# Layer 2 midpoint: the PSUM evacuation of seven product tiles is shared between ScalarE and VectorE, with a new semaphore `moved`

A Trainium2 kernel in raw Bass, reviewed for correctness before it was run.

## The reference

~~~python
import numpy as np
import jax
import jax.numpy as jnp
def _softmax(x, axis=-1):
    return jax.nn.softmax(x, axis=axis)
def _gelu(x):
    return jax.nn.gelu(x, approximate=True)
def _silu(x):
    return jax.nn.silu(x)
def _sigmoid(x):
    return jax.nn.sigmoid(x)
def _layernorm(x, axis=-1, eps=1e-5):
    m = jnp.mean(x, axis=axis, keepdims=True)
    v = jnp.var(x, axis=axis, keepdims=True)
    return (x - m) / jnp.sqrt(v + eps)
def _scatter_add(tgt, idx, src, axis=0):
    return tgt.at[idx].add(src)
def _segment_sum(src, seg, n):
    return jax.ops.segment_sum(src, seg, n)
kernel_name = 'mk_adj_preln_d4_adj_512_a4b08d'
def setup_inputs(seed: int = 0):
    np.random.seed(seed)
    _w = jnp.asarray
    def _rec_inputs():
        import jax
        import jax.numpy as jnp
        _gk = jax.random.key(seed)
        x = -0.0005207 + 1.001 * jax.random.normal(jax.random.fold_in(_gk, 1), (2708, 512), jnp.float32)
        _w = (1.0 + jnp.arange(2708, dtype=jnp.float32)) ** -0.5
        _w = _w / _w.mean()
        _pij = jnp.clip(0.0014771 * _w[:, None] * _w[None, :], 0.0, 1.0)
        _a = jax.random.uniform(jax.random.fold_in(_gk, 2), (2708, 2708)) < _pij
        _af = _a.astype(jnp.float32)
        adj = _af
        return x, adj
    x, adj = _rec_inputs()
    def _L0_gnn_setup():
        import jax, jax.numpy as jnp
        import numpy as np
        ALPHA = 0.2
        NEG_INF = -1000000000000.0
        key = jax.random.key(seed)
        k1, k2, k3, k4, k5 = jax.random.split(key, 5)
        N, F = (4096, 512)
        inp = jax.random.normal(k1, (N, F), dtype=jnp.float32)
        adj = jax.random.randint(k2, (N, N), 0, 2).astype(jnp.float32)
        W = jax.random.normal(k3, (F, F), dtype=jnp.float32) * (1.414 / np.sqrt(F))
        a = jax.random.normal(k4, (2 * F, 1), dtype=jnp.float32) * 0.05
        wtrans = jax.random.normal(k5, (2 * F, F), dtype=jnp.float32) * (1.414 / np.sqrt(1.5 * F))
        return {'inp': inp, 'adj': adj, 'W': W, 'a': a, 'wtrans': wtrans}
    _L0_gnn_all = _L0_gnn_setup()
    _L0_gnn_in = {k: v for k, v in _L0_gnn_all.items() if k in ('W', 'a', 'wtrans', )}
    del _L0_gnn_all
    def _L1_gnn_setup():
        import jax, jax.numpy as jnp
        import numpy as np
        N, IN_DIM, OUT_DIM, NHEAD = (4096, 512, 64, 8)
        LK_ALPHA = 0.2
        EPS = 1e-06
        NEG_FILL = -32768.0
        key = jax.random.key(seed)
        kx, kw, ka1, ka2, kg = jax.random.split(key, 5)
        x = jax.random.normal(kx, (N, IN_DIM), dtype=jnp.float32)
        lim_w = 1.414 * np.sqrt(6.0 / (IN_DIM + OUT_DIM * NHEAD))
        W = jax.random.uniform(kw, (IN_DIM, OUT_DIM * NHEAD), minval=-lim_w, maxval=lim_w, dtype=jnp.float32)
        lim_a = 1.414 * np.sqrt(6.0 / (OUT_DIM + NHEAD))
        a1 = jax.random.uniform(ka1, (OUT_DIM, NHEAD), minval=-lim_a, maxval=lim_a, dtype=jnp.float32)
        a2 = jax.random.uniform(ka2, (OUT_DIM, NHEAD), minval=-lim_a, maxval=lim_a, dtype=jnp.float32)
        adj = (jax.random.uniform(kg, (N, N)) < 0.05).astype(jnp.float32)
        adj = jnp.maximum(adj, jnp.eye(N, dtype=jnp.float32))
        graph = adj
        mask = adj.astype(bool)
        a_ln = jnp.ones((OUT_DIM,), dtype=jnp.float32)
        b_ln = jnp.zeros((OUT_DIM,), dtype=jnp.float32)
        return {'x': x, 'graph': graph, 'mask': mask, 'W': W, 'a1': a1, 'a2': a2, 'a_ln': a_ln, 'b_ln': b_ln}
    _L1_gnn_all = _L1_gnn_setup()
    _L1_gnn_in = {k: v for k, v in _L1_gnn_all.items() if k in ('W', 'a1', 'a2', 'a_ln', 'b_ln', )}
    del _L1_gnn_all
    def _L2_gnn_setup():
        import jax, jax.numpy as jnp
        import numpy as np
        KAPPA = -1.0
        EPS = 1e-10
        N, D_IN, D_OUT = (8192, 512, 512)
        def _artan_k(x):
            sc = np.sqrt(-KAPPA)
            return jnp.arctanh(jnp.clip(sc * x, -1.0 + 1e-07, 1.0 - 1e-07)) / sc
        def _tan_k(x):
            sc = np.sqrt(-KAPPA)
            return jnp.tanh(sc * x) / sc
        def _clamp_abs(x, eps=EPS):
            return jnp.where(x >= 0, 1.0, -1.0) * jnp.maximum(jnp.abs(x), eps)
        def _norm(x):
            return jnp.sqrt(jnp.maximum(jnp.sum(x * x, axis=-1, keepdims=True), EPS * EPS))
        def mobius_matvec(W, x):
            x_norm = _norm(x)
            mx = x @ W
            mx_norm = _norm(mx)
            res = _tan_k(mx_norm / x_norm * _artan_k(x_norm)) * (mx / mx_norm)
            return jnp.where(mx_norm <= EPS, 0.0, res)
        def mobius_scalar_mul(r, x):
            x_norm = _norm(x)
            return _tan_k(r * _artan_k(x_norm)) * (x / x_norm)
        def weighted_midpoint_lincomb(A, X):
            gamma = jnp.maximum(2.0 / (1.0 + KAPPA * jnp.sum(X * X, axis=-1, keepdims=True)), 1e-15)
            denom = _clamp_abs(A @ (gamma - 1.0))
            nom = A @ (gamma * X)
            two_mean = nom / denom
            sq = jnp.sum(two_mean * two_mean, axis=-1, keepdims=True)
            a_mean = two_mean / (1.0 + jnp.sqrt(jnp.maximum(1.0 + KAPPA * sq, EPS)))
            alpha = jnp.sum(A, axis=-1, keepdims=True)
            return mobius_scalar_mul(alpha, a_mean)
        def logmap0(x):
            xn = _norm(x)
            return _artan_k(xn) * x / xn
        def expmap0(u):
            un = _norm(u)
            return _tan_k(un) * u / un
        key = jax.random.key(seed)
        k1, k2, k3 = jax.random.split(key, 3)
        X = jax.random.normal(k1, (N, D_IN), dtype=jnp.float32) * 0.001
        A_hat = jax.random.uniform(k2, (N, N), dtype=jnp.float32) / N
        W = jax.random.normal(k3, (D_IN, D_OUT), dtype=jnp.float32) * 0.01
        return {'X': X, 'A_hat': A_hat, 'W': W}
    _L2_gnn_all = _L2_gnn_setup()
    _L2_gnn_in = {k: v for k, v in _L2_gnn_all.items() if k in ('W', )}
    del _L2_gnn_all
    def _L3_gnn_setup():
        import jax, jax.numpy as jnp
        import numpy as np
        N = 8192
        D_IN = 512
        D_OUT = 512
        NEG_BIG = -9000000000000000.0
        key = jax.random.key(seed)
        kx, ka, kw, kb, kn, ke = jax.random.split(key, 6)
        x = jax.random.normal(kx, (N, D_IN), dtype=jnp.float32)
        adj = (jax.random.uniform(ka, (N, N)) > 0.9).astype(jnp.float32)
        stdv = 1.0 / np.sqrt(D_OUT)
        weight = jax.random.uniform(kw, (D_IN, D_OUT), minval=-stdv, maxval=stdv, dtype=jnp.float32)
        bias = jax.random.uniform(kb, (D_OUT,), minval=-stdv, maxval=stdv, dtype=jnp.float32)
        node_w = jax.random.uniform(kn, (D_IN, 1), minval=-1.0, maxval=1.0, dtype=jnp.float32)
        stdv_e = 1.0 / np.sqrt(D_IN)
        edge_w = jax.random.uniform(ke, (D_IN, D_IN), minval=-stdv_e, maxval=stdv_e, dtype=jnp.float32)
        return {'x': x, 'adj': adj, 'weight': weight, 'bias': bias, 'node_w': node_w, 'edge_w': edge_w}
    _L3_gnn_all = _L3_gnn_setup()
    _L3_gnn_in = {k: v for k, v in _L3_gnn_all.items() if k in ('weight', 'bias', 'node_w', 'edge_w', )}
    del _L3_gnn_all
    return {
        "x": x,
        "adj": adj,
        "L0_gnn_W": _L0_gnn_in["W"],
        "L0_gnn_a": _L0_gnn_in["a"],
        "L0_gnn_wtrans": _L0_gnn_in["wtrans"],
        "L1_gnn_W": _L1_gnn_in["W"],
        "L1_gnn_a1": _L1_gnn_in["a1"],
        "L1_gnn_a2": _L1_gnn_in["a2"],
        "L1_gnn_a_ln": _L1_gnn_in["a_ln"],
        "L1_gnn_b_ln": _L1_gnn_in["b_ln"],
        "L2_gnn_W": _L2_gnn_in["W"],
        "L3_gnn_weight": _L3_gnn_in["weight"],
        "L3_gnn_bias": _L3_gnn_in["bias"],
        "L3_gnn_node_w": _L3_gnn_in["node_w"],
        "L3_gnn_edge_w": _L3_gnn_in["edge_w"],
    }
def reference(x, adj, L0_gnn_W, L0_gnn_a, L0_gnn_wtrans, L1_gnn_W, L1_gnn_a1, L1_gnn_a2, L1_gnn_a_ln, L1_gnn_b_ln, L2_gnn_W, L3_gnn_weight, L3_gnn_bias, L3_gnn_node_w, L3_gnn_edge_w):
    import jax
    import jax.numpy as jnp
    def _L0_gnn_ref(inp, adj, W, a, wtrans):
        import jax, jax.numpy as jnp
        import numpy as np
        ALPHA = 0.2
        NEG_INF = -1000000000000.0
        F_out = W.shape[1]
        h = inp @ W
        Wh1 = h @ a[:F_out, :]
        Wh2 = h @ a[F_out:, :]
        e = jax.nn.leaky_relu(Wh1 + Wh2.T, ALPHA)
        mask = adj > 0
        attention = jax.nn.softmax(jnp.where(mask, e, NEG_INF), axis=1)
        negative_attention = -jax.nn.softmax(jnp.where(mask, -e, NEG_INF), axis=1)
        h_prime = attention @ inp
        h_prime_negative = negative_attention @ inp
        h_prime_double = jnp.concatenate([h_prime, h_prime_negative], axis=1)
        new_h_prime = h_prime_double @ wtrans
        return jax.nn.elu(new_h_prime)
    def _L1_gnn_ref(x, graph, mask, W, a1, a2, a_ln, b_ln):
        import jax, jax.numpy as jnp
        import numpy as np
        N, IN_DIM, OUT_DIM, NHEAD = (4096, 512, 64, 8)
        LK_ALPHA = 0.2
        EPS = 1e-06
        NEG_FILL = -32768.0
        n = x.shape[0]
        nX = (x @ W).reshape(n, NHEAD, OUT_DIM).transpose(1, 0, 2)
        mean = nX.mean(-1, keepdims=True)
        std = jnp.std(nX, axis=-1, ddof=1, keepdims=True)
        nX = a_ln * (nX - mean) / (std + EPS) + b_ln
        at1 = jnp.einsum('kno,ok->kn', nX, a1)[:, :, None]
        at2 = jnp.einsum('kno,ok->kn', nX, a2)[:, :, None]
        kg = at1 + at2.transpose(0, 2, 1)
        kg = jax.nn.leaky_relu(kg, negative_slope=LK_ALPHA)
        kg = kg * graph[None, :, :]
        mg = jnp.where(mask[None, :, :], kg, NEG_FILL)
        attention = jax.nn.softmax(mg, axis=-1)
        y = attention @ nX + nX
        y = y.transpose(1, 0, 2).reshape(n, NHEAD * OUT_DIM)
        return jax.nn.elu(y)
    def _L2_gnn_ref(X, A_hat, W):
        import jax, jax.numpy as jnp
        import numpy as np
        KAPPA = -1.0
        EPS = 1e-10
        N, D_IN, D_OUT = (8192, 512, 512)
        def _artan_k(x):
            sc = np.sqrt(-KAPPA)
            return jnp.arctanh(jnp.clip(sc * x, -1.0 + 1e-07, 1.0 - 1e-07)) / sc
        def _tan_k(x):
            sc = np.sqrt(-KAPPA)
            return jnp.tanh(sc * x) / sc
        def _clamp_abs(x, eps=EPS):
            return jnp.where(x >= 0, 1.0, -1.0) * jnp.maximum(jnp.abs(x), eps)
        def _norm(x):
            return jnp.sqrt(jnp.maximum(jnp.sum(x * x, axis=-1, keepdims=True), EPS * EPS))
        def mobius_matvec(W, x):
            x_norm = _norm(x)
            mx = x @ W
            mx_norm = _norm(mx)
            res = _tan_k(mx_norm / x_norm * _artan_k(x_norm)) * (mx / mx_norm)
            return jnp.where(mx_norm <= EPS, 0.0, res)
        def mobius_scalar_mul(r, x):
            x_norm = _norm(x)
            return _tan_k(r * _artan_k(x_norm)) * (x / x_norm)
        def weighted_midpoint_lincomb(A, X):
            gamma = jnp.maximum(2.0 / (1.0 + KAPPA * jnp.sum(X * X, axis=-1, keepdims=True)), 1e-15)
            denom = _clamp_abs(A @ (gamma - 1.0))
            nom = A @ (gamma * X)
            two_mean = nom / denom
            sq = jnp.sum(two_mean * two_mean, axis=-1, keepdims=True)
            a_mean = two_mean / (1.0 + jnp.sqrt(jnp.maximum(1.0 + KAPPA * sq, EPS)))
            alpha = jnp.sum(A, axis=-1, keepdims=True)
            return mobius_scalar_mul(alpha, a_mean)
        def logmap0(x):
            xn = _norm(x)
            return _artan_k(xn) * x / xn
        def expmap0(u):
            un = _norm(u)
            return _tan_k(un) * u / un
        XW = mobius_matvec(W, X)
        AXW = weighted_midpoint_lincomb(A_hat, XW)
        return expmap0(jax.nn.relu(logmap0(AXW)))
    def _L3_gnn_ref(x, adj, weight, bias, node_w, edge_w):
        import jax, jax.numpy as jnp
        import numpy as np
        N = 8192
        D_IN = 512
        D_OUT = 512
        NEG_BIG = -9000000000000000.0
        node_att = jax.nn.softmax(x @ node_w, axis=0)
        h = x @ edge_w
        e = h @ h.T
        e = jnp.where(adj > 0, e, NEG_BIG)
        edge_att = jax.nn.softmax(e, axis=1)
        combined_att = node_att * edge_att
        support = x @ weight
        output = adj * combined_att @ support
        return output + bias
    h = jnp.maximum(_layernorm(x, axis=-1), 0.0)
    x = x + _L0_gnn_ref(h, adj, L0_gnn_W, L0_gnn_a, L0_gnn_wtrans)
    h = jnp.maximum(_layernorm(x, axis=-1), 0.0)
    x = x + _L1_gnn_ref(h, adj, adj, L1_gnn_W, L1_gnn_a1, L1_gnn_a2, L1_gnn_a_ln, L1_gnn_b_ln)
    h = jnp.maximum(_layernorm(x, axis=-1), 0.0)
    x = x + _L2_gnn_ref(h, adj, L2_gnn_W)
    h = jnp.maximum(_layernorm(x, axis=-1), 0.0)
    x = x + _L3_gnn_ref(h, adj, L3_gnn_weight, L3_gnn_bias, L3_gnn_node_w, L3_gnn_edge_w)
    return x
_drawn_inputs = setup_inputs
def setup_inputs(seed=0):
    import zlib
    import numpy as np
    out = dict(_drawn_inputs(seed))
    spreads = {'L1_gnn_a_ln': (1.0, 0.2), 'L1_gnn_b_ln': (0.0, 0.1)}
    factors = {'L2_gnn_W': 3.458,
     'L3_gnn_weight': 8.0,
     'L3_gnn_bias': 4.515,
     'L3_gnn_node_w': 8.0,
     'L3_gnn_edge_w': 8.0}
    for name, (base, spread) in spreads.items():
        noise = np.random.default_rng([zlib.crc32(name.encode()), seed]).standard_normal(out[name].shape)
        drawn = base * np.exp(spread * noise) if base else spread * noise
        out[name] = jnp.asarray(drawn.astype(out[name].dtype))
    for name, factor in factors.items():
        out[name] = (out[name] * factor).astype(out[name].dtype)
    return out
~~~

## The kernel before

This version passed the check below.

Parts that the change does not touch are left out, as marked.

~~~python
import math
from contextlib import ExitStack
import concourse.bass as bass
from concourse import mybir
F32 = mybir.dt.float32
F16 = mybir.dt.float16
BF16 = mybir.dt.bfloat16
F8 = mybir.dt.float8e5
U32 = mybir.dt.uint32
ALU = mybir.AluOpType
ACT = mybir.ActivationFunctionType
AXX = mybir.AxisListType.X
RMAX = bass.bass_isa.ReduceOp.max
RADD = bass.bass_isa.ReduceOp.add
P = 128
N = 2708
T = -(-N // P)
NP = T * P
LAST = N - (T - 1) * P
D = 512
KC = D // P
H = 8
DH = D // H
IB = T // 2
BW = 2 * P
BIG = 1e30
CLAMP = 1e28
WS = 64.0
XMAX = 1.0 - 2.0 ** -23
ATMAX = 8.317766
CHUNKS = [(0, 2), (2, 4), (6, 6), (12, 6), (18, 4)]
# ... lines 32 to 40 left out
class Kit:
    def __init__(self, nc, stack, prefix):
        self.nc, self.stack, self.prefix, self.semaphores = nc, stack, prefix, []
    def sb(self, name, shape, dt=F32, side=None):
        return self.stack.enter_context(self.nc.sbuf_tensor(f"{self.prefix}_{name}", [P] + list(shape), dt, side=side))
    def ps(self, name, shape, dt=F32):
        return self.stack.enter_context(self.nc.psum_tensor(f"{self.prefix}_{name}", [P] + list(shape), dt))
    def sems(self, names):
        made = [self.nc.alloc_semaphore(f"{self.prefix}_{n}") for n in names.split()]
# ... lines 50 to 211 left out
def prep0(nc, dram, keep):
    with ExitStack() as stack:
# ... lines 214 to 221 left out
        CA = D - DH
# ... lines 223 to 256 left out
        with nc.Block() as block:
# ... lines 258 to 380 left out
            def _(dve):
# ... lines 382 to 460 left out
                dve.wait_ge(cs_ready, 1)
                dve.tensor_scalar(cd[:], main[:, 0, D:2 * D], 1.0 / (WS * N), None, ALU.mult).then_inc(cd_made, 1)
                dve.wait_ge(cd_made, 1)
                dve.scalar_tensor_tensor(cd[:], main[:, 0, 0:D], 1.0 / (WS * N), cd[:], ALU.mult, ALU.subtract).then_inc(cd_made, 1)
        kit.close()
def attention0(nc, dram, keep):
    with ExitStack() as stack:
        kit = Kit(nc, stack, "m0")
        HJ, UNITS, TOP = T // 2, IB * T, 2.0 ** 15
        CA = D - DH
        RR, RS, RE, RM, RP = 2, 3, 2, 3, 5
# ... lines 472 to 482 left out
        COPIES = (0, 32, 64)
# ... lines 484 to 500 left out
        DEN_AT, EVACUATE_AT, ISO_AT, PLUS_AT, FINISH_AT = 1, (2, 4), (15, 16), 18, 20
        O_AT, ELU_AT, SIDE_O_AT, SIDE_AT = (1, 3), 17, 6, 8
# ... lines 503 to 841 left out
def prep1(nc, dram, keep):
    with ExitStack() as stack:
# ... lines 844 to 846 left out
        NX = D + 2 * H
# ... lines 848 to 850 left out
        CH = [(2, 2), (4, 2), (6, 6), (12, 6), (18, 4)]
# ... lines 852 to 875 left out
        with nc.Block() as block:
# ... lines 877 to 931 left out
            def _(act):
# ... lines 933 to 943 left out
                def finish(t, b):
                    act.wait_ge(prod_done, done(t))
                    act.wait_ge(c_stored[b], 8 * (t - b) + 16)
                    act.activation(c_out[:, b, :], main[:, b, :], ACT.Copy, scale=1 / WS).then_inc(c_made, 1)
                    act.activation(c[:, 0, ds(t, 1), 0:DH].rearrange("p o d -> p (o d)"), main[:, b, 0:DH], ACT.Copy, scale=1 / WS).then_inc(c_copied, 1)
                    act.wait_ge(ss_done, free(t))
                    act.activation(sq[:, b, :], main[:, b, :], ACT.Square, scale=1 / WS).then_inc(sq_made, 1)
                def weights_2(k):
                    act.wait_ge(w2_in, 16)
# ... lines 953 to 969 left out
            def _(pe):
# ... lines 971 to 977 left out
                def products(t, b):
                    pe.wait_ge(lo_done, done(t))
                    pe.wait_ge(sq_made, free(t))
                    if isinstance(t, int) and t == 1:
                        pe.wait_ge(iso_copied, 1)
                    split_product(pe, main[:, b, :], hT_hi[:, b], hT_lo[:, b], w_hi, w_lo, slice(0, D))
                    pe.wait_ge(dots_done, done(t - 1))
                    last = split_product(pe, small[:, b, 0:2 * H], hT_hi[:, b], hT_lo[:, b], w_hi, w_lo, slice(D, NX))
                    last.then_inc(prod_done, 1)
                pe.transpose(main[0:T, 1, 0:P], keep["iso"][:], keep["ident"][:]).then_inc(iso_turned, 1)
                pipeline(pe, (2, transpose), (1, products),
                         before=[(-1, lambda: pe.wait_ge(w_in, 32))])
# ... lines 990 to 998 left out
            def _(dve):
# ... lines 1000 to 1018 left out
                dve.wait_ge(iso_turned, 1)
                dve.tensor_copy(isoT[0:T, :], main[0:T, 1, 0:P], saturate=False).then_inc(iso_copied, 1)
                here = lambda n_c: dve.wait_ge(x_in[n_c], 16)
                def moments_of(t, b):
# ... lines 1023 to 1028 left out
                def shift_of(t, b):
                    if not (isinstance(t, int) and t < 2):
                        shift(dve, t, b, mv, std, rstd, nmr, h_ready, s, gate)
                pipeline(dve, (0, dots), (2, split), (5, moments_of), (4, shift_of), (0, sum_squares),
# ... lines 1033 to 1067 left out
YS = 4096.0
STEEP = 2.0 ** 80
LS = 2048.0
ISO_LOW, ISO, NEVER = 64, 96, 1e9
# ... lines 1072 to 1075 left out
def attention1(nc, dram, keep):
    with ExitStack() as stack:
        kit = Kit(nc, stack, "m1")
        NB, CJ = 2, 4
        CH = [(j0, min(CJ, T - j0)) for j0 in range(0, T, CJ)]
        NC, ALL = len(CH), H * NB
        RA, RB, RU, RC = 3, 3, 2, 3
        HT, WIDE = T // 2, T // 2 * P
        OWN = {1: (6,), 4: (18,)}
# ... lines 1085 to 1093 left out
        FIRST, LAST_G = 4, ALL - 1
        Y, Y_AT = T * P, (0, 2 * FIRST * D)
# ... lines 1096 to 1110 left out
        r, f2, d1, d2, nv = (keep[n] for n in ("r1", "f2", "d1", "d2", "nv"))
        c_in, y_out = (kit.sems(n) for n in ("c_in0 c_in1 c_in2", "y_out0 y_out1"))
        (set_up, scaled, column_made, row_made, yf_made, yhi_made, ylo_made, above_made, own_made, b_ready, c_ready, b_used, c_used,
         part_made, num_made, den_made, rden_made, yo_made, stretched, y_made, e_made, eone_made, ones_made, y_packed, column_copied, column_turned, spread_made) = kit.sems(
            "set_up scaled column_made row_made yf_made yhi_made ylo_made above_made own_made b_ready c_ready b_used c_used "
            "part_made num_made den_made rden_made yo_made stretched y_made e_made eone_made ones_made y_packed column_copied column_turned spread_made")
        (first_in, rx_made, rstats_made, rmv_made, rvar_made, rstd_made, rrstd_made, rnmr_made, rh_made) = kit.sems(
            "first_in rx_made rstats_made rmv_made rvar_made rstd_made rrstd_made rnmr_made rh_made")
        def acc_view(g):
# ... lines 1120 to 1135 left out
        def own_before(q):
            return sum(len(own(i)) for i in range(q + 1))
        with nc.Block() as block:
            @block.sync
# ... lines 1140 to 1543 left out
XS = 2.0 ** -10
EMIN = 2.0 ** -25
# ... lines 1546 to 1609 left out
def midpoint2(nc, dram, keep):
    with ExitStack() as stack:
        kit = Kit(nc, stack, "m2")
        HJ, EA = T // 2, 12
        FIRST, FD = 4, 2
        GROUPS = [(4, 2), (6, 2), (8, 6), (14, 8)]
        x_all, rel, at_pairs = keep["x_all"], keep["rel"], keep["at_first"]
        at = at_pairs[:].bitcast(F8)
        mx = rel
        h = kit.sb("h", [2, D])
        hT_hi, hT_lo = kit.sb("hT_hi", [2, KC, P], F16), kit.sb("hT_lo", [2, KC, P], F16)
# ... lines 1621 to 1625 left out
        NX = 2 * D + 1
# ... lines 1627 to 1631 left out
        ss, sm = keep["ss"], keep["sm"]
        tp = kit.ps("tp", [2, KC, P])
        main = kit.ps("main", [2, D])
        small = kit.ps("small", [2, 512])
        hi, lo = tp[:].rearrange("p b k c -> p b (k c)"), main
        xs_lo, factor = keep["xs_lo"], keep["factor"]
        xs_hi, gcol, CA = keep["xs_hi"][:, :, 0:D], keep["xs_hi"][:, :, D:D + 3], D - DH
        xs_narrow = keep["xs_hi"][:, :, CA:D + 3]
        DUOS = T // 2
        y_in, x_in = (kit.sems(" ".join(f"{n}{d}" for d in range(DUOS))) for n in ("y_in", "x_in"))
        at_in = kit.sems("at_in0 at_in1")
        (w2_in, x_made, stats_made, mv_made, var_made, std_made, rstd_made, nmr_made, h_ready, hsq_made,
         tp_ready, hi_ready, lo_made, mx_done, mx_made, msq_made, link2, asked2, answered2, co_made, xhi_made, diff_made, xs_made,
         g_made, g_ones) = kit.sems(
            "w2_in x_made stats_made mv_made var_made std_made rstd_made nmr_made h_ready hsq_made "
            "tp_ready hi_ready lo_made mx_done mx_made msq_made link2 asked2 answered2 co_made xhi_made diff_made xs_made "
            "g_made g_ones")
        (prod_done, half_used, low_made, nom_made, sm_made, acc_free, nsq_made, rel_made, rsq_made, ss_done, link, asked,
         answered, gate, w_in, w_hi_made, w_lo_made, x_packed, side_made, gate2) = kit.sems(
            "prod_done half_used low_made nom_made sm_made acc_free nsq_made rel_made rsq_made ss_done link asked "
            "answered gate w_in w_hi_made w_lo_made x_packed side_made gate2")
        x3_made, x3_stats, x3_mv, x3_var, x3_std, x3_rstd, x3_nmr, x3_h = kit.sems(
            "x3_made x3_stats x3_mv x3_var x3_std x3_rstd x3_nmr x3_h")
        early = slice(0, T - 4)
        batches = (slice(0, EA), slice(EA, T))
        x_t, y_t = tiles(dram["x1"]), tiles(dram["y1"])
        both = lambda d: slice(2 * d, 2 * d + 2)
        group_of = lambda t: [t0 <= t < t0 + n for t0, n in GROUPS].index(True)
        duos_of = lambda g: range(GROUPS[g][0] // 2, (GROUPS[g][0] + GROUPS[g][1]) // 2)
        X_AT = range(EA + 5, T)
        SETTLE_AT = (0, 1, 2, 3, 4, 6, 7, 8, 9)
        def h_of(t):
            return first_h(x_all, t) if t < FIRST else h[:, t % 2, :]
        def loop_blocks(eng, step, first, between, rows_of_x3):
            first()
            with eng.Fori(1, IB - 2) as ib:
                for q in range(2):
                    step(ib, q)
            between()
            for q in range(2):
                step(IB - 2, q)
            rows_of_x3()
            for q in range(2):
                step(IB - 1, q)
        with nc.Block() as block:
            @block.sync
            def _(sp):
                for ring in (acc_free, nom_made, rsq_made, ss_done):
                    sp.sem_inc(ring, 2)
                for i, part in enumerate((w2_hi, w2_lo)):
                    sp.dma_start(part, dram["w2s"][i]).then_inc(w2_in, 16)
                for d in range(FD, DUOS):
                    sp.dma_start(mx[:, both(d), :], y_t[:, both(d), :]).then_inc(y_in[d], 16)
                    if d < 2 * FD:
                        sp.wait_ge(tp_ready, 2 * (d - FD) + 2)
# ... lines 1687 to 1696 left out
                    sp.dma_start(at_pairs[:, half], dram["at8"][:, half * HJ:(half + 1) * HJ, ds(ib * P, P)]).then_inc(at_in[half], 16)
                load(1, 0)
                load(1, 1)
                sp.dma_start(xs_hi[32:32 + LAST, T - 1, :], xs_lo[0:LAST, T - 1, :]).then_inc(x_packed, 16)
                with sp.Fori(2, IB) as ib:
                    load(ib, 0)
                    load(ib, 1)
            @block.tensor
            def _(pe):
                def transpose(t):
                    if t >= FIRST:
                        pe.wait_ge(h_ready, t + 1 - FIRST)
                    if t >= 2:
                        pe.wait_ge(lo_made, t - 1)
                    for k in range(KC):
                        last = pe.transpose(tp[:, t % 2, k, :], h_of(t)[:, k * P:(k + 1) * P], keep["ident"][:])
                    last.then_inc(tp_ready, 1)
                def products(t):
                    pe.wait_ge(lo_made, t + 1)
                    if t >= 2:
                        pe.wait_ge(msq_made, t - 1)
                    split_product(pe, main[:, t % 2, :], hT_hi[:, t % 2], hT_lo[:, t % 2], w2_hi, w2_lo, slice(0, D)).then_inc(mx_done, 1)
                def first_block(j, q):
                    if j == 0:
                        pe.wait_ge(lo_made, T - 1 + q)
                        pe.wait_ge(msq_made, T - 1 + q)
                        pe.wait_ge(acc_free, free(q))
                    if j % HJ == 0 and q == 0:
                        pe.wait_ge(at_in[j // HJ], 16)
                    if q == 0:
                        pe.wait_ge(xs_made, j + 1)
                    if j in (0, EA):
                        pe.wait_ge(g_made, 1 if j < EA else 2)
                        pe.wait_ge(g_ones, 2)
                    a = at[:, j // HJ, j % HJ, q * P:(q + 1) * P]
                    ends = dict(start=(j == 0), stop=(j == T - 1))
                    pe.matmul(lo[:, q, :], a, xs_lo[:, j, :], **ends)
                    pe.matmul(hi[:, q, 0:CA], a, xs_hi[:, j, 0:CA], **ends)
                    last = pe.matmul(small[:, q, 0:DH + 3], a, xs_narrow[:, j, :], **ends)
                    if j == HJ - 1 and q == 1:
                        last.then_inc(half_used, 1)
                    if j == T - 1:
                        last.then_inc(prod_done, 1)
# ... lines 1740 to 1756 left out
                def first():
                    transpose(0)
                    for t in range(T):
# ... lines 1760 to 1763 left out
                        products(t)
                    order = [(j, q) for q in range(2) for j in range(EA)]
                    order += [(j, q) for j in range(EA, T - 4) for q in range(2)]
                    order += [(j, q) for q in range(2) for j in range(T - 4, T)]
                    for j, q in order:
# ... lines 1769 to 1774 left out
            def _(act):
                def root_of(g):
                    t0, n = GROUPS[g]
                    act.wait_ge(var_made, g + 1)
                    act.activation(std[:, t0:t0 + n], std[:, t0:t0 + n], ACT.Sqrt).then_inc(std_made, 1)
                def normalise(t):
                    act.wait_ge(nmr_made, group_of(t) + 1)
                    act.wait_ge(tp_ready, t - 1)
                    act.wait_ge(hsq_made, t - 1)
                    act.activation(h[:, t % 2, :], x_all[:, t, :], ACT.Relu, bias=nmr[:, t:t + 1], scale=rstd[:, t:t + 1]).then_inc(h_ready, 1)
                    act.wait_ge(h_ready, t + 1 - FIRST)
                    square(t)
                def square(t):
                    if 2 <= t < FIRST:
                        act.wait_ge(hsq_made, t - 1)
                    act.activation(sq[:, t % 2, 0, :], h_of(t), ACT.Square, accum_out=ssq[:, 0, t:t + 1]).then_inc(hsq_made, 1)
                def high(t):
                    act.wait_ge(tp_ready, t + 1)
                    if t >= 2:
                        act.wait_ge(mx_done, t - 1)
                    act.activation(hT_hi[:, t % 2], tp[:, t % 2], ACT.Copy).then_inc(hi_ready, 1)
                def finish(t):
                    act.wait_ge(mx_done, t + 1)
                    act.activation(mx[:, t, :], main[:, t % 2, :], ACT.Copy, scale=1 / WS).then_inc(mx_made, 1)
                    if t >= 2:
                        act.wait_ge(msq_made, t - 1)
                    act.activation(sq[:, t % 2, 1, :], main[:, t % 2, :], ACT.Square, scale=1 / WS,
                                   accum_out=ssq[:, 1, t:t + 1]).then_inc(msq_made, 1)
                questions = [question for of in batches for question in hyperbolic_questions(ssq[:, :, of], v[:, :, of])]
                def answer(n):
                    out, function, of, scale = questions[n]
                    act.wait_ge(asked2, n + 1)
                    act.activation(out, of, function, scale=scale).then_inc(answered2, 1)
                def tile(ib, q):
                    t = 2 * ib + q
                    act.wait_ge(prod_done, t + 1)
                    act.wait_ge(nom_made, free(t))
                    act.activation(lowp[:, q, :], lo[:, q, :], ACT.Copy, scale=1 / LS).then_inc(low_made, 1)
                    act.wait_ge(nom_made, done(t))
                    act.wait_ge(ss_done, free(t))
                    act.activation(sq[:, q, 0, :], nom[:, q, :], ACT.Square).then_inc(nsq_made, 1)
                    act.wait_ge(rel_made, t + 1)
                    act.activation(sq[:, q, 1, :], flat(rel[:, ds(t, 1), :]), ACT.Square).then_inc(rsq_made, 1)
                def first():
                    square(0)
# ... lines 1820 to 1822 left out
                    square(2)
                    square(3)
                    for t in range(T):
                        if t == 0:
                            high(2)
                            root_of(0)
                        if t == 2:
                            high(3)
                        for g in (1, 2, 3):
                            if t + 3 == GROUPS[g][0]:
                                root_of(g)
                        if FIRST <= t + 2 < T:
                            normalise(t + 2)
                        if FIRST <= t + 1 < T:
                            high(t + 1)
                        finish(t)
                        if t - EA in range(3):
                            answer(t - EA)
                    for n in range(3, 6):
                        answer(n)
                    act.wait_ge(co_made, 1)
                    for t in range(EA, T):
                        act.activation(xs_hi[:, t, :], mx[:, t, :], ACT.Copy, scale=v[:, 9, t:t + 1]).then_inc(xhi_made, 1)
                    for q in range(2):
                        tile(0, q)
                    act.wait_ge(w_in, 16)
                    act.activation(w3_hi[:, :, 0, D:D + 1], w[:, :, 2 * D:NX], ACT.Copy, scale=WS).then_inc(w_hi_made, 1)
                    for k in range(KC):
                        act.activation(w3_hi[:, k, :, 0:D], two(w, k), ACT.Copy, scale=WS).then_inc(w_hi_made, 1)
                def rows_of_x3():
                    act.wait_ge(x3_var, 1)
                    act.activation(std[:, 0:2], std[:, 0:2], ACT.Sqrt).then_inc(x3_std, 1)
                    act.wait_ge(x3_nmr, 1)
                    for t in range(2):
                        act.activation(rel[:, t, :], x_all[:, t, :], ACT.Relu, bias=nmr[:, t:t + 1], scale=rstd[:, t:t + 1]).then_inc(x3_h, 1)
                loop_blocks(act, tile, first, lambda: answers(act, asked, answered, factor_questions(ss[:, :, early], v[:, :, early])), rows_of_x3)
                act.wait_ge(x3_h, 2)
            @block.vector
            def _(dve):
                def residual(d):
                    dve.wait_ge(y_in[d], 16)
                    dve.wait_ge(x_in[d], 16)
                    dve.scalar_tensor_tensor(x_all[:, both(d), :], mx[:, both(d), :], -1.0, x_all[:, both(d), :],
                                             ALU.add, ALU.add).then_inc(x_made, 1)
                def moments_of(d):
# ... lines 1868 to 1894 left out
                def high_rows(t):
                    dve.tensor_scalar(xs_hi[:, t, :], mx[:, t, :], v[:, 9, t:t + 1], None, ALU.mult).then_inc(xhi_made, 1)
                def low_rows(t):
                    dve.wait_ge(xhi_made, t + 1)
                    dve.scalar_tensor_tensor(mx[:, t, :], mx[:, t, :], v[:, 9, t:t + 1], xs_hi[:, t, :],
                                             ALU.mult, ALU.subtract).then_inc(diff_made, 1)
                def scale_rows(t):
                    dve.wait_ge(diff_made, t + 1)
                    dve.tensor_scalar(xs_lo[:, t, :], mx[:, t, :], LS, None, ALU.mult).then_inc(xs_made, 1)
                def early_rows(t):
                    high_rows(t)
# ... lines 1906 to 1930 left out
                def first():
                    dve.memset(gcol[:, :, 2], 1.0).then_inc(g_ones, 1)
                    dve.wait_ge(g_ones, 1)
                    dve.memset(gcol[32:64, T - 1, 2:3], 0.0).then_inc(g_ones, 1)
                    split(0)
                    ch = Chain(dve, link2, asked2, answered2)
                    chains = [hyperbolic(ch, ssq[:, :, of], v[:, :, of], gcol[:, of]) for of in batches]
                    rows_made = 0
                    for t in range(T):
                        if t + 1 < T:
                            split(t + 1)
                        if t in SETTLE_AT:
                            settle(2 + SETTLE_AT.index(t))
                        for g in range(len(GROUPS)):
                            if t == SETTLE_AT[GROUPS[g][0] // 2 + GROUPS[g][1] // 2 - 3]:
                                variance(g)
                            if t == GROUPS[g][0] - 3:
                                shift_of(g)
                        if t == EA:
                            dve.wait_ge(msq_made, EA)
                            dve.wait_ge(hsq_made, EA)
                        if EA <= t < EA + 5 and next(chains[0], "made") == "made":
                            dve.sem_inc(g_made, 1)
                        if t in X_AT:
                            for _ in range(2):
                                early_rows(rows_made)
                                rows_made += 1
                    for t in range(rows_made, EA):
                        early_rows(t)
                    low_rows(EA - 1)
                    scale_rows(EA - 1)
                    dve.wait_ge(msq_made, T)
                    dve.wait_ge(hsq_made, T)
                    for _ in chains[1]:
                        pass
                    dve.sem_inc(co_made, 1)
                    dve.memset(gcol[32:64, T - 1, 0:2], 0.0).then_inc(g_made, 1)
                    for t in range(EA, T):
                        low_rows(t)
                        if t > EA:
                            scale_rows(t - 1)
                    scale_rows(T - 1)
                    for q in range(2):
                        tile(0, q)
                    dve.wait_ge(w_hi_made, 1)
# ... lines 1976 to 2000 left out
def prep3(nc, dram, keep):
    with ExitStack() as stack:
# ... lines 2003 to 2005 left out
        CA = D - DH
# ... lines 2007 to 2013 left out
        tp = kit.ps("tp", [2, KC, P])
        main = kit.ps("main", [2, D])
        edge = kit.ps("edge", [2, KC, P])
        small = kit.ps("small", [2, 512])
        s_hi, s_lo, e_hi, e_lo = (keep[n] for n in ("s_hi", "s_lo", "e_hi", "e_lo"))
        s = dict(zip("stats mv var std rstd nmr".split(), kit.sems("stats mv var std rstd nmr")))
        late_link, late_asked, late_answered = kit.sems("late_link late_asked late_answered")
        (gate, a0_in, a0_made, x_made, x_out, h_ready, tp_ready, hi_ready, lo_done, prod_done, s_hi_made, s_lo_done,
         e_hi_made, e_lo_done, nl_done) = kit.sems(
            "gate a0_in a0_made x_made x_out h_ready tp_ready hi_ready lo_done prod_done s_hi_made s_lo_done "
            "e_hi_made e_lo_done nl_done")
        with nc.Block() as block:
            @block.sync
            def _(sp):
                for ring in tuple(s.values()) + (lo_done, prod_done, s_lo_done, e_lo_done, nl_done, h_ready, x_made):
                    sp.sem_inc(ring, 2)
                for c, (t0, n) in enumerate(CHUNKS):
                    sp.wait_ge(x_made, t0 + n)
                    sp.dma_start(tiles(dram["x3"])[:, t0:t0 + n, :], x_all[:, t0:t0 + n, :]).then_inc(x_out, 16)
                    if c == 2:
                        sp.dma_start(a0, dram["adj"][0:P, 0:N]).then_inc(a0_in, 16)
                sp.wait_ge(x_out, 16 * len(CHUNKS))
            @block.scalar
            def _(act):
# ... lines 2038 to 2052 left out
                def finish(t, b):
                    act.wait_ge(prod_done, done(t))
                    act.activation(flat(s_hi[:, ds(t, 1), 0:CA]), main[:, b, 0:CA], ACT.Copy, scale=1 / WS)
                    act.wait_ge(nl_done, done(t))
                    act.activation(flat(s_hi[:, ds(t, 1), CA:D]), small[:, b, 0:DH], ACT.Copy, scale=1 / WS).then_inc(s_hi_made, 1)
# ... lines 2058 to 2071 left out
            def _(pe):
# ... lines 2073 to 2079 left out
                def products(t, b):
                    pe.wait_ge(lo_done, done(t))
                    pe.wait_ge(s_lo_done, free(t))
                    parted_product(pe, main[:, b, 0:CA], small[:, b, 0:DH + 1], hT_hi[:, b], hT_lo[:, b], w_hi[:, :, 0], w_lo[:, :, 0],
                                   slice(0, CA), slice(CA, D + 1))
                    pe.wait_ge(e_lo_done, free(t))
# ... lines 2086 to 2094 left out
            def _(dve):
# ... lines 2096 to 2116 left out
                def low(t, b):
                    dve.wait_ge(s_hi_made, t + 1)
                    dve.scalar_tensor_tensor(flat(s_lo[:, ds(t, 1), 0:CA]), main[:, b, 0:CA], 1 / WS, flat(s_hi[:, ds(t, 1), 0:CA]),
                                             ALU.mult, ALU.subtract)
                    dve.scalar_tensor_tensor(flat(s_lo[:, ds(t, 1), CA:D]), small[:, b, 0:DH], 1 / WS, flat(s_hi[:, ds(t, 1), CA:D]),
# ... lines 2122 to 2131 left out
def attention3(nc, dram, keep):
    with ExitStack() as stack:
        kit = Kit(nc, stack, "m3")
        CW, SB, RL, RX = 512, 3, 3, 3
        low = nc.dram_tensor("low3", (T, P, (T - 1) * P), F32).ap()
        rows = lambda t: LAST if t == T - 1 else P
        first = lambda t: t * P
        EC = [[(n0, min(CW, N - n0)) for n0 in range(first(t), N, CW)] for t in range(T)]
        BASE = [sum(len(EC[i]) for i in range(t)) for t in range(T + 1)]
        GROUPS = [[(g, min(8, T - g)) for g in range(t, T, 8)] for t in range(T)]
        GBASE = [sum(len(GROUPS[i]) for i in range(t)) for t in range(T + 1)]
# ... lines 2143 to 2148 left out
        mm, nmb = kit.sb("mm", [4, P]), kit.sb("nmb", [P])
        mx, nm, rs, co = kit.sb("mx", [2, 8]), kit.sb("nm", [2, 1]), kit.sb("rs", [2, 1]), kit.sb("co", [2, 1])
        x, bias = kit.sb("x", [RX, D]), kit.sb("bias", [D])
        valid, ne, one = kit.sb("valid", [T]), kit.sb("ne", [T]), kit.sb("one", [4, 1])
# ... lines 2153 to 2157 left out
        s_hi, s_lo, e_hi, e_lo, node, nl, am0 = (keep[n] for n in ("s_hi", "s_lo", "e_hi", "e_lo", "node", "nl", "am0"))
        x_in, l_in, l_out, out_done = (kit.sems(" ".join(f"{n}{i}" for i in range(r)))
                                       for n, r in (("x_in", RX), ("l_in", 2), ("l_out", RL), ("out_done", RX)))
        (bias_in, a_in, at_in, am_made, tail_made, sc_made, tt_made, sc_used, maxt_made, lm_made, nm_made, nmb_made, mb_made, sub_made,
         expu_made, hiu_made, expl_made, hil_made, lou_made, lol_made, t_hi, t_lo, wt_hi, wt_lo, rsum_made, added, tree,
         link, acc_made, part_made, fin_made, s_packed, v_in, v_link, node_link, m_made, m_all, z_made, z_all) = kit.sems(
            "bias_in a_in at_in am_made tail_made sc_made tt_made sc_used maxt_made lm_made nm_made nmb_made mb_made sub_made "
            "expu_made hiu_made expl_made hil_made lou_made lol_made t_hi t_lo wt_hi wt_lo rsum_made added tree "
# ... lines 2166 to 2170 left out
        CUT = (T - 1) * P
# ... lines 2172 to 2183 left out
        STORED = [(t, c) for t in range(T) for c in range(len(EC[t])) if pieces(t, c)]
        SLOT = {tc: i % RL for i, tc in enumerate(STORED)}
        def writes(slot, upto):
            return 16 * sum(len(pieces(*tc)) for tc in upto if SLOT[tc] == slot)
        def stored_until(t):
            return [tc for tc in STORED if tc[0] <= t]
        def earlier(t, c):
            return STORED[:STORED.index((t, c))]
        def after_chunk(t):
            last = max(len(EC[t + 1]) - 1, 0)
            if t == 0:
                return [2 + g for g in range(len(GROUPS[t]))]
            return [min(2 * g, last) for g in range(len(GROUPS[t]))]
        def lower(t):
            return em[:, t % 2, 0:t, 0:rows(t)]
# ... lines 2199 to 2217 left out
        TREE = [0, 1]
        for t in range(2, T):
            TREE.append(TREE[-1] + len(tree_steps(t)))
        with nc.Block() as block:
            @block.sync
            def _(sp):
# ... lines 2224 to 2239 left out
                def store_low(t, c):
                    if not pieces(t, c):
                        return
                    slot, n0 = SLOT[t, c], beyond(t, c)[0]
# ... lines 2244 to 2259 left out
                for r0, part in ((32, s_lo), (64, s_hi)):
                    sp.dma_start(s_hi[r0:r0 + LAST, T - 1, :], part[0:LAST, T - 1, :]).then_inc(s_packed, 16)
                for c in range(len(EC[0])):
                    store_low(0, c)
                load_mask(2)
                for t in range(T):
                    if t + 2 < T:
                        load_low(t + 2)
                    if t + 3 < T:
                        load_mask(t + 3)
                    for c in range(len(EC[t + 1]) if t + 1 < T else 0):
                        store_low(t + 1, c)
                    if t + 1 < T:
# ... lines 2273 to 2276 left out
                for i, out in enumerate(out_done):
                    sp.wait_ge(out, 16 * len(range(i, T, RX)))
            @block.gpsimd
            def _(pool):
# ... lines 2281 to 2286 left out
            def _(pe):
# ... lines 2288 to 2297 left out
                def transposes(t, g):
                    j0, nj = GROUPS[t][g]
                    r, q = rows(t), GBASE[t] + g
                    if g == 0:
                        pe.wait_ge(lou_made, t + 1)
                    for part, half, made, moved in ((w_hi, 0, t_hi, wt_hi), (w_lo, 1, t_lo, wt_lo)):
                        if q > 0:
                            pe.wait_ge(moved, q)
                        last = None
                        for j in range(nj if half == 0 else low_tiles(t, g)):
# ... lines 2308 to 2349 left out
                SPREAD_AT = 4
                for c in range(len(EC[0])):
                    chunk(0, c)
                pe.wait_ge(tail_made, 1)
                for t in range(T):
                    if t + 1 < T:
                        for c in range(len(EC[t + 1])):
                            chunk(t + 1, c)
                            for g, at_c in enumerate(after_chunk(t)):
# ... lines 2359 to 2368 left out
            def _(dve):
# ... lines 2370 to 2374 left out
                def upper(t, c):
# ... lines 2376 to 2384 left out
                    dve.tensor_tensor_reduce(emf[0:r, b, n0:n0 + n], sc[0:r, q % SB, 0:n], added_mask, 1.0, -3e38,
                                             ALU.add, ALU.max, mx[0:r, b, c + 1:c + 2]).then_inc(tt_made, 1)
                def move(t, g):
                    j0, nj = GROUPS[t][g]
# ... lines 2389 to 2415 left out
                def row_max(t):
# ... lines 2417 to 2419 left out
                    if t > 0:
                        dve.wait_ge(maxt_made, t)
                        dve.tensor_reduce(mx[0:r, b, 0:1], maxT[0:r, :], AXX, ALU.max).then_inc(lm_made, 1)
                        dve.wait_ge(lm_made, t)
                    dve.wait_ge(tt_made, BASE[t + 1])
                    dve.tensor_reduce(nm[0:r, b, :], mx[0:r, b, (0 if t > 0 else 1):1 + len(EC[t])], AXX, ALU.max, negate=True).then_inc(nm_made, 1)
                def row_copies(t):
                    r, b = rows(t), t % 2
# ... lines 2428 to 2481 left out
                dve.wait_ge(bias_in, 16)
                for c in range(len(EC[0])):
                    upper(0, c)
                    if c == 0:
# ... lines 2486 to 2492 left out
                for t in range(T):
                    if t + 1 < T:
                        for c in range(len(EC[t + 1])):
                            upper(t + 1, c)
                            for g, at_c in enumerate(after_chunk(t)):
# ... lines 2498 to 2518 left out
            def _(act):
# ... lines 2520 to 2531 left out
                def evacuate(t, c):
# ... lines 2533 to 2543 left out
                    if c == 0 and t + 1 < T:
# ... lines 2545 to 2549 left out
                        last = act.activation(em[:, (t + 1) % 2, t, 0:r], sc[:, q % SB, P:P + r], ACT.Copy)
                    if last is not None:
                        last.then_inc(sc_used, 1)
                def exp_upper(t):
# ... lines 2554 to 2579 left out
                act.sem_inc(am_made, 1)
                for c in range(len(EC[0])):
                    evacuate(0, c)
                    if c == 0:
# ... lines 2584 to 2587 left out
                for t in range(T):
                    if t + 1 < T:
                        for c in range(len(EC[t + 1])):
                            evacuate(t + 1, c)
                            for g, at_c in enumerate(after_chunk(t)):
# ... lines 2593 to 2601 left out
def build(nc, dram):
    dram = dram | {"w1s": nc.dram_tensor("w1s", (2, P, KC * (D + 2 * H)), F16).ap(),
                   "w2s": nc.dram_tensor("w2s", (2, P, KC, D), F16).ap(),
                   "at8": nc.dram_tensor("at8", (P, T, NP // 2), F16).ap(), "rows3": nc.dram_tensor("rows3", (3 * T, P), F32).ap(), "isos": nc.dram_tensor("isos", (T, P // 2), F16).ap()}
    with ExitStack() as stack:
# ... lines 2607 to 2614 left out
        keep["w1_in"], keep["x1_out"] = (nc.alloc_semaphore(n) for n in ("w1_in", "x1_out"))
# ... lines 2616 to 2624 left out
        with ExitStack() as layer:
# ... lines 2626 to 2628 left out
            keep["u_in"] = [nc.alloc_semaphore(f"u_in{i}") for i in range(2)]
# ... lines 2630 to 2677 left out
SCRATCH = {"rows": (2 * T, P), "rows1": (H * T, P), "at16": (IB, P, T, BW), "x1": (NP, D), "x2": (NP, D), "x3": (NP, D),
           "c1": (NP, D), "y1": (NP, D), "part2": (NP, D)}
def kernel(**inputs):
# ... lines 2681 to 2684 left out
    dram = {name: nc.dram_tensor(name, a.shape, F32, kind="ExternalInput").ap() for name, a in arrays.items()}
    for name, shape in SCRATCH.items():
        dram[name] = nc.dram_tensor(name, shape, F16 if name == "at16" else F32).ap()
    dram["out"] = nc.dram_tensor("out", (N, D), F32, kind="ExternalOutput").ap()
# ... lines 2689 to 2692 left out
~~~

## The change

In the product pipeline of `midpoint2`, ScalarE evacuates every tile of `main` with a scaled Copy into `mx` and also squares it for the row norms. The change takes the Copy of tiles 10 to 16 off ScalarE and gives it to VectorE as a `tensor_scalar` multiply by 1/WS, in the stretch before VectorE starts on `early_rows`. A new semaphore `moved` lets the tensor engine reuse the bank and lets later readers of `mx` know that the rows are there. The result should be the same, with ScalarE less loaded in the middle of the pipeline.

~~~diff
--- before.py
+++ after.py
@@ -1649,8 +1649,9 @@
         (prod_done, half_used, low_made, nom_made, sm_made, acc_free, nsq_made, rel_made, rsq_made, ss_done, link, asked,
          answered, gate, w_in, w_hi_made, w_lo_made, x_packed, side_made, gate2) = kit.sems(
             "prod_done half_used low_made nom_made sm_made acc_free nsq_made rel_made rsq_made ss_done link asked "
             "answered gate w_in w_hi_made w_lo_made x_packed side_made gate2")
+        moved = kit.sems("moved")[0]
         x3_made, x3_stats, x3_mv, x3_var, x3_std, x3_rstd, x3_nmr, x3_h = kit.sems(
             "x3_made x3_stats x3_mv x3_var x3_std x3_rstd x3_nmr x3_h")
         early = slice(0, T - 4)
         batches = (slice(0, EA), slice(EA, T))
@@ -1658,8 +1659,9 @@
         both = lambda d: slice(2 * d, 2 * d + 2)
         group_of = lambda t: [t0 <= t < t0 + n for t0, n in GROUPS].index(True)
         duos_of = lambda g: range(GROUPS[g][0] // 2, (GROUPS[g][0] + GROUPS[g][1]) // 2)
         X_AT = range(EA + 5, T)
+        MOVED = range(EA - 2, EA + 5)
         SETTLE_AT = (0, 1, 2, 3, 4, 6, 7, 8, 9)
         def h_of(t):
             return first_h(x_all, t) if t < FIRST else h[:, t % 2, :]
         def loop_blocks(eng, step, first, between, rows_of_x3):
@@ -1714,8 +1716,10 @@
                 def products(t):
                     pe.wait_ge(lo_made, t + 1)
                     if t >= 2:
                         pe.wait_ge(msq_made, t - 1)
+                    if t - 2 in MOVED:
+                        pe.wait_ge(moved, t - 1 - MOVED[0])
                     split_product(pe, main[:, t % 2, :], hT_hi[:, t % 2], hT_lo[:, t % 2], w2_hi, w2_lo, slice(0, D)).then_inc(mx_done, 1)
                 def first_block(j, q):
                     if j == 0:
                         pe.wait_ge(lo_made, T - 1 + q)
@@ -1794,9 +1798,10 @@
                         act.wait_ge(mx_done, t - 1)
                     act.activation(hT_hi[:, t % 2], tp[:, t % 2], ACT.Copy).then_inc(hi_ready, 1)
                 def finish(t):
                     act.wait_ge(mx_done, t + 1)
-                    act.activation(mx[:, t, :], main[:, t % 2, :], ACT.Copy, scale=1 / WS).then_inc(mx_made, 1)
+                    if t not in MOVED:
+                        act.activation(mx[:, t, :], main[:, t % 2, :], ACT.Copy, scale=1 / WS).then_inc(mx_made, 1)
                     if t >= 2:
                         act.wait_ge(msq_made, t - 1)
                     act.activation(sq[:, t % 2, 1, :], main[:, t % 2, :], ACT.Square, scale=1 / WS,
                                    accum_out=ssq[:, 1, t:t + 1]).then_inc(msq_made, 1)
@@ -1840,8 +1845,9 @@
                             answer(t - EA)
                     for n in range(3, 6):
                         answer(n)
                     act.wait_ge(co_made, 1)
+                    act.wait_ge(moved, len(MOVED))
                     for t in range(EA, T):
                         act.activation(xs_hi[:, t, :], mx[:, t, :], ACT.Copy, scale=v[:, 9, t:t + 1]).then_inc(xhi_made, 1)
                     for q in range(2):
                         tile(0, q)
@@ -1950,8 +1956,13 @@
                             dve.wait_ge(msq_made, EA)
                             dve.wait_ge(hsq_made, EA)
                         if EA <= t < EA + 5 and next(chains[0], "made") == "made":
                             dve.sem_inc(g_made, 1)
+                        if t in MOVED:
+                            dve.wait_ge(mx_done, t + 1)
+                            dve.tensor_scalar(mx[:, t, :], main[:, t % 2, :], 1 / WS, None, ALU.mult).then_inc(moved, 1)
+                        if t == X_AT[0]:
+                            dve.wait_ge(moved, len(MOVED))
                         if t in X_AT:
                             for _ in range(2):
                                 early_rows(rows_made)
                                 rows_made += 1
~~~

## The check

The check is the build for the chip, then a run in the instruction-level simulator with its race detector on. The run must end, and the outputs must be finite and agree with the reference within bounds. The ways it can end:

A. it passes
B. a data race: two accesses to the same memory (SBUF, PSUM or DRAM) that nothing orders, a PSUM bank conflict among them
C. a semaphore race: a wait that different increments can meet, or an increment or clear that is not ordered with a wait and can change what the wait sees
D. deadlock or hang: instructions wait on each other for ever, whether the build finds the cycle, the simulator stops, or the run times out
E. NaN or inf turns up in an output or on the way
F. wrong values: finite, but they differ from the reference by more than the check allows
G. a read of memory that was never written or still holds another tile's data, or an access out of bounds
H. the build refuses the kernel: no space, an operand or instruction that the hardware rules do not allow, or a check of the builder such as low-precision accumulation
I. the chip stops the program with an error

## The review, before the run

Setting: `EA` = 12 and `T` = 22, so `MOVED` is 10..16 (seven tiles) and `X_AT` is 17..21. `main` is `[2, D]` in fp32, so each `main[:, t % 2, :]` is exactly one 2 KiB PSUM bank over all 128 partitions.

**Readers of the bank (least trusted).** Before the change, ScalarE alone read `main[:, t % 2, :]`, first by Copy and then by Square.
- For tiles 10..16, VectorE now runs `dve.wait_ge(mx_done, t + 1)` and `tensor_scalar(mx[:, t, :], main[:, t % 2, :], ...)`.
- ScalarE runs `act.wait_ge(mx_done, t + 1)`, an old `msq_made` wait, and Square on the same bank.
- Nothing orders the two: ScalarE waits for `moved` only after the whole loop, and VectorE does not wait for that tile's `msq_made`.

Both are released by the same increment. The high copy and `split(t + 1)` need the transposes but not `products(t)`, so they can finish while the twelve or so matmuls of `products(t)` run. Both engines then tend to sit at `mx_done` and start together. In trips 10 and 11 VectorE has little else to do.

The bytes agree, since both accesses are reads. The Trainium skill's PSUM page, however, counts two engines on one bank and quadrant as a collision, with a ScalarE read against a VectorE read included.

The file seems to respect this elsewhere. In `prep3`, `act.wait_ge(nl_done, done(t))` stands before ScalarE's read of `small[:, b, 0:DH]`. VectorE apparently takes the node column from that bank, and no data dependence explains the wait. In the same function VectorE's `low` waits for `s_hi_made` before it reads `main`. The new code has no such wait.

**PE reuse of the bank.** `products(t)` with `t - 2 in MOVED` waits for `moved >= t - 11`. That is 1 at t = 12 (tile 10 moved) and 7 at t = 18 (tile 16 moved). The old `msq_made` wait still covers Square. `first_block` comes after `products(18)` on PE. Safe.

**Counts.** `moved` rises seven times, on VectorE only, and is waited for at up to 7. No other increment can meet its waits. `kit.sems("moved")[0]` suits a function that returns a list. `mx_made` now ends at 15 instead of 22. No shown line waits for it; a hidden wait for more would hang.

**Deadlock.**
- VectorE in trip t waits for `products(t)`. That needs `lo_made` t+1 (split(t), trip t-1), Square of t-2 and `moved` of t-2, all earlier work.
- `shift_of(3)` at t = 11 precedes the new wait, so `normalise(14)` gets its `nmr`.
- `answer(0..2)` on ScalarE follow finish(12..14). The matching chain step in trips 12..14 precedes the new wait in its own trip.
- `products(12)` does not need `answer(0)`. No cycle found.

**Readers of `mx`.**
- `early_rows` for tiles 10 and 11 come after `dve.wait_ge(moved, len(MOVED))` at t = 17, which covers the same-engine read after write.
- ScalarE's `xs_hi` copies of tiles 12..16 come after its own wait for 7.
- Other tiles keep their order through `msq_made` and `co_made`.
- The DMA that filled `mx` with y1 rows was awaited through `y_in` by VectorE's `residual`, long before the new write.

**Numerics and rules.** 1/WS is 2^-6, so the multiply is the same scaling. A VectorE read of fp32 PSUM with an immediate is legal, and `prep0` uses the same form. `sq` and `ssq` are untouched. No memory is read before it is written.

What remains is the unordered pair of reads on one bank. If the detector treats only accesses with a write as conflicts, the change passes.

A 0.27, B 0.62, C 0.01, D 0.05, E 0.01, F 0.01, G 0.01, H 0.01, I 0.01

Forecast: B.

## The result

The version failed with a data race.

~~~text
PsumBankConflict: PSUM bank conflict (core 0): Activation READ(m2_main) and the earlier DVE READ(m2_main) both use PSUM bank 2, partitions 0-31, and nothing orders them: the earlier instruction is DVE instruction #1867 and engine Activation is only synchronized with DVE instructions through #1859. Two engines may not access one 2048-byte PSUM bank within the same 32-partition quadrant at the same time, reads included and whether or not their bytes overlap (here partitions 0-127 on DVE and 0-127 on Activation): the bank is one single-ported RAM per partition and the hardware does not arbitrate. On trn2 the NEFF runs to completion and NRT reports TRAINIUM_NC_ERROR_TYPE_PSUM_COLLISION (NRT_EXEC_COMPLETED_WITH_ERR, code 1004), a colliding read can return corrupted data and a colliding Activation or DVE write is mostly dropped; measured for every pairing of a PE write, an Activation read or write and a DVE read or write in one block, clean across quadrants and across banks. Order the two with a semaphore wait, or put them on different banks. (neuron-cc's scheduler fences such pairs, in a pass concourse does not run; Tile serializes the accesses to each PSUM bank.)
Prior Instruction I-34787 : DVE TensorScalarPtr wait:S[m2_mx_done]>=11 out=[dt.float32@right_rel_set+5120:[[11264, 128], [1, 512]]] in=[dt.float32@m2_main_set:[[1024, 128], [1, 512]], 0.015625] op0=AluOpType.mult reverse0=False op1=AluOpType.bypass reverse1=False apply_transpose=False is_tensor_scalar_addr=False is_scalar_tensor_tensor=False is_tensor_tensor_scan=False negate_second_output=False  update:S[m2_moved]++1
Current Instruction I-34394 : ACT Activation wait:S[m2_msq_made]>=9 out=[dt.float32@m2_sq_set+512:[[2048, 128], [1, 512]], dt.float32@m2_ssq_set+32:[[44, 128], [1, 1]]] in=[dt.float32@m2_main_set:[[1024, 128], [1, 512]], 0, 0.015625, 0] func=ActivationFunctionType.Square  update:S[m2_msq_made]++1
~~~

## The repair

A later version passed the same check. Against the failing version:

~~~diff
--- before.py
+++ after.py
@@ -1709,22 +1709,22 @@
                     if t >= FIRST:
                         pe.wait_ge(h_ready, t + 1 - FIRST)
                     if t >= 2:
                         pe.wait_ge(lo_made, t - 1)
                     for k in range(KC):
                         last = pe.transpose(tp[:, t % 2, k, :], h_of(t)[:, k * P:(k + 1) * P], keep["ident"][:])
                     last.then_inc(tp_ready, 1)
                 def products(t):
                     pe.wait_ge(lo_made, t + 1)
-                    if t >= 2:
-                        pe.wait_ge(msq_made, t - 1)
                     if t - 2 in MOVED:
                         pe.wait_ge(moved, t - 1 - MOVED[0])
+                    elif t >= 2:
+                        pe.wait_ge(msq_made, t - 1)
                     split_product(pe, main[:, t % 2, :], hT_hi[:, t % 2], hT_lo[:, t % 2], w2_hi, w2_lo, slice(0, D)).then_inc(mx_done, 1)
                 def first_block(j, q):
                     if j == 0:
                         pe.wait_ge(lo_made, T - 1 + q)
                         pe.wait_ge(msq_made, T - 1 + q)
                         pe.wait_ge(acc_free, free(q))
                     if j % HJ == 0 and q == 0:
                         pe.wait_ge(at_in[j // HJ], 16)
                     if q == 0:
@@ -1797,19 +1797,22 @@
                     if t >= 2:
                         act.wait_ge(mx_done, t - 1)
                     act.activation(hT_hi[:, t % 2], tp[:, t % 2], ACT.Copy).then_inc(hi_ready, 1)
                 def finish(t):
                     act.wait_ge(mx_done, t + 1)
                     if t not in MOVED:
                         act.activation(mx[:, t, :], main[:, t % 2, :], ACT.Copy, scale=1 / WS).then_inc(mx_made, 1)
                     if t >= 2:
                         act.wait_ge(msq_made, t - 1)
-                    act.activation(sq[:, t % 2, 1, :], main[:, t % 2, :], ACT.Square, scale=1 / WS,
+                    if t in MOVED:
+                        act.wait_ge(moved, t + 1 - MOVED[0])
+                    of, by = (mx[:, t, :], 1.0) if t in MOVED else (main[:, t % 2, :], 1 / WS)
+                    act.activation(sq[:, t % 2, 1, :], of, ACT.Square, scale=by,
                                    accum_out=ssq[:, 1, t:t + 1]).then_inc(msq_made, 1)
                 questions = [question for of in batches for question in hyperbolic_questions(ssq[:, :, of], v[:, :, of])]
                 def answer(n):
                     out, function, of, scale = questions[n]
                     act.wait_ge(asked2, n + 1)
                     act.activation(out, of, function, scale=scale).then_inc(answered2, 1)
                 def tile(ib, q):
                     t = 2 * ib + q
                     act.wait_ge(prod_done, t + 1)
~~~

## Which parts matter

Each of these was run through the same check:

- only the part of the repair at lines 1718 to 1722 (from `if t >= 2:`) of the failing version: failed with a data race, as before
- only the part of the repair at lines 1806 to 1806 (from `act.activation(sq[:, t % 2, 1, :], main[:, t % 2, :], ACT.Square, scal`) of the failing version: passed the check

## Why

The fault is a pair of unordered reads of one PSUM bank. VectorE's new copy reads the bank in `dve.tensor_scalar(mx[:, t, :], main[:, t % 2, :], 1 / WS, None, ALU.mult).then_inc(moved, 1)`. ScalarE's old Square reads it in `act.activation(sq[:, t % 2, 1, :], main[:, t % 2, :], ACT.Square, scale=1 / WS, ...)`.

Before the change, ScalarE did both the Copy and the Square of each tile, so one engine read the bank and program order was enough. The change moved the Copy of tiles 10..16 to VectorE and left the Square where it was.

**The message is tile 10 on both sides.**
- The VectorE instruction waits for `m2_mx_done` >= 11. With `dve.wait_ge(mx_done, t + 1)` that is t = 10. Its output offset is 5120 = 10 * 512.
- The ScalarE instruction waits for `m2_msq_made` >= 9. With `act.wait_ge(msq_made, t - 1)` that is t = 10. Its accumulator offset is 32 = 22 + 10, the second row of `ssq` at column 10.
- Tile 10 is even, so both read `main[:, 0, :]` on partitions 0-127. The tool calls this bank 2.

**Nothing orders the two.** Both engines wait for `mx_done` >= 11, which PE raises when `products(10)` ends. ScalarE's other wait is on its own Square of tile 8. Its only wait for `moved` stands after the whole loop, in `act.wait_ge(moved, len(MOVED))`. VectorE does not wait for tile 10's `msq_made` before its copy; `dve.wait_ge(msq_made, EA)` comes two trips later. The new wait in `products` holds PE back from the bank; it puts no order between its two readers. By the code shown the same pair exists for tiles 11..16; the tool reports the pair of tile 10.

**What removes it.** The part at line 1806 passed the check alone. For moved tiles ScalarE now runs `act.wait_ge(moved, t + 1 - MOVED[0])`, which is 1 at t = 10 and 7 at t = 16, and squares `mx[:, t, :]` with scale 1.0. ScalarE no longer touches the bank for these tiles, so no pair is left. The wait also orders the Square after VectorE's write of `mx`. The value squared is main / 64 either way, and 1/WS is a power of two, so the norms keep their meaning. This is a cure, not a way to silence the detector.

**What has nothing to do with it.** The part at lines 1718 to 1722 alone failed with a data race, as before. It replaces the `msq_made` wait in `products` by `moved` for t - 2 in `MOVED`. Once the Square reads `mx`, PE need not wait for it before it reuses the bank, so this only relaxes an ordering. In the failing version alone it would also have taken away PE's direct wait for ScalarE's Square of `main`.

**Not settled.** The wait on `moved` with the Square still reading `main` would by the code also order the two reads, and the old `msq_made` wait in `products` would still hold PE back until the Square is done. That smaller repair was not run. The runs also do not show whether any value came out wrong; the check stopped at the conflict.

## On a chip

Yes, whenever the two reads overlap in time, which is possible because one `mx_done` increment releases both. The Trainium skill's PSUM page measures a ScalarE read against a VectorE read of one bank and quadrant as a collision: the run ends with status 1004 and the readers mostly get wrong data, here the row in `mx` or the norm in `ssq`. That this kernel overlaps them on a chip was not run.

## The review in hindsight

The forecast was B and the cause was named: VectorE's `tensor_scalar` and ScalarE's Square on the same `main[:, t % 2, :]`, released by the same increment, with no wait between them. The step that decided it was listing who reads the bank after the change and looking for a wait that joins the readers. It found that "ScalarE waits for `moved` only after the whole loop" and that VectorE does not wait for that tile's `msq_made`.

The second deciding step was to count two reads as a conflict on PSUM. The review backed this with the skill's PSUM page and with the file's own `act.wait_ge(nl_done, done(t))` in `prep3`. The 0.27 left on A rested on the doubt whether the detector counts read against read; the tool's message says "reads included".

The other counts held: the run of the line 1806 part kept the change's `moved` waits in `products` and after the loop, and it passed.

## What to carry to other kernels

When one of two reads of a PSUM tile moves to another engine, check the two readers against each other as well as each reader against the writer. Two engines on one bank and 32-partition quadrant need an order even if both only read, and a wait on the writer's semaphore does not give it: it releases both at once. The repair that passed here let one engine evacuate the bank and had the other wait for the copy and read it from SBUF; whoever next writes the bank or the SBUF copy must still be checked against these reads.
